# A change to a kernel

A Trainium2 kernel in raw Bass. Each change is traced through the code before it is run; then its result is given, and at the end why.

## The inputs

From the reference program:

~~~python
kernel_name = 'mk_seq_preln_d1_jaxref_r8_34f60e'
_drawn_inputs = setup_inputs
def setup_inputs(seed: int=0):
    np.random.seed(seed)
    _w = jnp.asarray
    def _L0_attn_setup():
        import jax, jax.numpy as jnp
        import numpy as np
        EPS = 1e-05
        NUM_HEADS = 16
        FEATURE_DIM = 16
        CHUNK = 64
        def _phi(x):
            f = x.shape[-1]
            return (x[..., :, None] * x[..., None, :]).reshape(*x.shape[:-1], f * f)
        key = jax.random.key(seed)
        ks = jax.random.split(key, 5)
        b, l, d = (4, 256, 128)
        h, f = (NUM_HEADS, FEATURE_DIM)
        hd = d // h
        scale = 0.02
        return {'hidden_states': jax.random.normal(ks[0], (b, l, d), jnp.float32), 'Wq': jax.random.normal(ks[1], (d, h * f), jnp.float32) * scale, 'Wk': jax.random.normal(ks[2], (d, h * f), jnp.float32) * scale, 'Wv': jax.random.normal(ks[3], (d, h * hd), jnp.float32) * scale, 'Wo': jax.random.normal(ks[4], (h * hd, d), jnp.float32) * scale}
    _L0_attn_in = _L0_attn_setup()
    def _L0_ffn_setup():
        import jax, jax.numpy as jnp
        import numpy as np
        B, S, D, E, K = (4, 256, 128, 8, 2)
        H = 4 * D
        key = jax.random.key(seed)
        ks = jax.random.split(key, 4)
        sc = lambda n: 1.0 / np.sqrt(n)
        return {'x': jax.random.normal(ks[0], (B, S, D), jnp.float32), 'gate_w': jax.random.normal(ks[1], (D, E), jnp.float32) * sc(D), 'gate_b': jnp.zeros((E,), jnp.float32), 'w1': jax.random.normal(ks[2], (E, D, H), jnp.float32) * sc(D), 'b1': jnp.zeros((E, H), jnp.float32), 'w2': jax.random.normal(ks[3], (E, H, D), jnp.float32) * sc(H), 'b2': jnp.zeros((E, D), jnp.float32)}
    _L0_ffn_in = _L0_ffn_setup()
    _d = {'L0_attn_hidden_states': _L0_attn_in['hidden_states'], 'L0_attn_Wq': _L0_attn_in['Wq'], 'L0_attn_Wk': _L0_attn_in['Wk'], 'L0_attn_Wv': _L0_attn_in['Wv'], 'L0_attn_Wo': _L0_attn_in['Wo'], 'L0_ffn_gate_w': _L0_ffn_in['gate_w'], 'L0_ffn_gate_b': _L0_ffn_in['gate_b'], 'L0_ffn_w1': _L0_ffn_in['w1'], 'L0_ffn_b1': _L0_ffn_in['b1'], 'L0_ffn_w2': _L0_ffn_in['w2'], 'L0_ffn_b2': _L0_ffn_in['b2']}
    _x0 = _d['L0_attn_hidden_states']
    _d['L0_attn_hidden_states'] = jax.random.normal(jax.random.fold_in(jax.random.key(seed), 1), (16, 256, 128), dtype=_x0.dtype)
    del _x0
    return _d
def setup_inputs(seed=0):
    import zlib
    import numpy as np
    out = dict(_drawn_inputs(seed))
    spreads = {'L0_ffn_gate_b': (0.0, 0.1), 'L0_ffn_b1': (0.0, 0.1), 'L0_ffn_b2': (0.0, 0.1)}
    factors = {}
    for name, (base, spread) in spreads.items():
        noise = np.random.default_rng([zlib.crc32(name.encode()), seed]).standard_normal(out[name].shape)
        drawn = base * np.exp(spread * noise) if base else spread * noise
        out[name] = jnp.asarray(drawn.astype(out[name].dtype))
    for name, factor in factors.items():
        out[name] = (out[name] * factor).astype(out[name].dtype)
    return out
~~~

## The kernel

This version passes the check below. Parts that the changes do not touch are left out, as marked.

~~~python
import math
import numpy as np
import concourse.bass as bass
from concourse import mybir
from contextlib import ExitStack
def after(engine, semaphore, count):
    if not (isinstance(count, int) and count <= 0):
        engine.wait_ge(semaphore, count)
def attention_moe_kernel(nc, x, Wq, Wk, Wv, Wo, gate_w, gate_b, w1, b1, w2, b2, out):
    fp32 = mybir.dt.float32
    bf16 = mybir.dt.bfloat16
    i32 = mybir.dt.int32
    ALU = mybir.AluOpType
    ACT = mybir.ActivationFunctionType
    AX = mybir.AxisListType
    NB, L, D = x.shape
    P = 128
    NTK = L // P
    H, F, HD = 16, 16, 8
    E, _, FF = w1.shape
    FC = FF // P
    TOK = NB * L
    LN_EPS = 1e-5
    ATT_EPS = 1e-5
    TINY = 1e-30
    Q_SCALE = float(F) ** -0.5
    HG = P // F
    NG = H // HG
    GROUPS = 4
    GH = H // GROUPS
    STRIP = 32
    SUB = 16
    SW = L + P
    PAIR = 2
    NP = NB // PAIR
    PT = PAIR * NTK
    DE = D + E
    ROWW = D + 3
    MEAN, FACTOR, IDCOL = D, D + 1, D + 2
    SHIFT = MEAN
    REGION = TOK + P
    PADDED = 3
    NOWHERE = TOK
    TILES = TOK // P + E - 1
    EARLY = NP - 2
    WAVE = EARLY * PT - (E - 1)
    LENGTH = (WAVE, TILES - WAVE)
    PACK, BITS = 8, 3
    WORDS = -(-max(LENGTH) // PACK)
    WIDE = WORDS * PACK
    XR, W1, Y, XWT = 20, 6, 10, 4
    region = nc.dram_tensor("expert_rows", (E * REGION + P, ROWW), fp32, kind="Internal").ap()
    ctx = ExitStack()
    with ctx:
        def sb(name, shape, dt=fp32):
            return ctx.enter_context(nc.sbuf_tensor(name, shape, dt))
        def sem(name):
            return ctx.enter_context(nc.semaphore(name))
# ... lines 59 to 72 left out
        before = sb("before", [P, P], bf16)
# ... lines 74 to 76 left out
        parity = sb("parity", [P, 2])
# ... lines 78 to 81 left out
        pad_rows = sb("pad_rows", [P, PADDED, ROWW])
# ... lines 83 to 96 left out
        k_sb = [[sb(f"k_sb{i}{r}", [P, NG * L]) for r in range(2)] for i in range(2)]
        v_ext = [sb(f"v_ext{i}", [P, NTK, 2, H // 2, STRIP]) for i in range(2)]
        scores = [sb(f"scores{g}", [P, GH, 3, P]) for g in range(GROUPS)]
        u_sb = sb("u_sb", [P, NG, L // STRIP, 2, SUB])
        den = sb("den", [P, NG * L // STRIP, 2])
        rden = sb("rden", [P, NG * L // STRIP, 2])
        o_sb = sb("o_sb", [P, L // STRIP, NG, 2, HD])
# ... lines 104 to 142 left out
        sc = ctx.enter_context(nc.psum_tensor("sc", [P, GH, 512], fp32))
        av, p5, p6, p7 = [ctx.enter_context(nc.psum_tensor(n, [P, 512], fp32)) for n in ("av", "p5", "p6", "p7")]
        projected = p7[:, 0:NTK * DE].rearrange("p (j d) -> p j d", j=NTK)
# ... lines 146 to 152 left out
        gate_in = sem("gate_in")
        bias_in = sem("bias_in")
        moe_w = sem("moe_w")
        pads_in = sem("pads_in")
        pool_const = sem("pool_const")
        pool_step = sem("pool_step")
        dve_const = sem("dve_const")
# ... lines 160 to 169 left out
        q_done = sem("q_done")
        k_done = sem("k_done")
        q_ready = sem("q_ready")
        k_ready = sem("k_ready")
        v_done = sem("v_done")
        v_ready = sem("v_ready")
        scored = sem("scored")
        squared = sem("squared")
        masked = sem("masked")
        av_done = sem("av_done")
        u_ready = sem("u_ready")
        den_step = sem("den_step")
# ... lines 182 to 214 left out
        y_out = [sem(f"y_out{i}") for i in range(Y)]
        ATTN_WEIGHTS = 2 * 16
        MOE_WEIGHTS = 3 * 16
        PADS = (REGION // (PADDED * P) + 1) * 16
        CORE, LATE, TAIL, LOGITS, CHOICE, SEND = 1, 2, 3, 4, 5, 6
        PERIODS = range(-1, NB + CORE)
        def of(p, lag):
            return p - lag if 0 <= p - lag < NB else None
        def pair_of(p, lag):
            return (p - lag) // PAIR if 0 <= p - lag < NB and (p - lag) % PAIR == 0 else None
        def ln1_count(b):
            return b + 1 if b < PAIR else b // PAIR + PAIR
        def of_pair(t, k):
            return t[:, PAIR * k:PAIR * k + PAIR]
        def flat(ap):
            return ap.rearrange("p b j -> p (b j)")
        def loaded(engine, table, most):
            return nc.values_load_multi_w_load_instructions(
                table, engines=[engine.engine], min_val=0, max_val=most,
                skip_runtime_bounds_check_because="the table's entries are clamped to that range")[1]
        def experts(engine, w):
            engine.wait_ge(table_ready[w], 1)
            words = loaded(engine, expert_i[w][0:1, :], E ** PACK - 1)
            return [(words[t // PACK] >> (BITS * (t % PACK))) & (E - 1) for t in range(LENGTH[w])]
        def written(engine, t):
            if t >= 0:
                engine.wait_ge(y_out[t % Y], 16 * (t // Y + 1))
        block = ctx.enter_context(nc.Block(no_gpsimd_drain=True))
        @block.sync
        def _(sp):
            def load_x(b):
                sp.dma_start(rows[:, b, :, 0:D], x[b].rearrange("(j p) d -> p j d", p=P)).then_inc(x_in[b], 16)
            load_x(0)
            sp.dma_start(wk_sb[:, :], Wk).then_inc(wk_in, 16)
            load_x(1)
            sp.dma_start(wq_sb[:, :], Wq).then_inc(attn_w, 16)
            sp.dma_start(gw_sb[:, :], gate_w).then_inc(gate_in, 16)
            sp.dma_start(wv_sb[:, 0:D], Wv).then_inc(attn_w, 16)
            by_half = Wo.rearrange("(g c x) n -> g c x n", g=NG, x=2 * HD)
            for c in range(GH):
                for g in range(NG):
                    at = STRIP * c + 2 * HD * g
                    sp.dma_start(wo_sb[at:at + 2 * HD, 0:D], by_half[g, c]).then_inc(wo_in, 16)
            for b in range(2, 6):
                load_x(b)
            sp.dma_start(gb_sb[:, :], gate_b.partition_broadcast(P)).then_inc(bias_in, 16)
            for b in range(6, NB):
                load_x(b)
            sp.dma_start(w2_sb[:, :].rearrange("p (e c n) -> p e c n", e=E, c=FC),
                         w2.rearrange("e (c f) n -> f e c n", c=FC)).then_inc(moe_w, 16)
            sp.dma_start(b1_rows[:, :], b1.rearrange("e (c f) -> (e c) f", f=P)).then_inc(moe_w, 16)
            sp.dma_start(b2_sb[:, :], b2.rearrange("e n -> (e n)").partition_broadcast(P)).then_inc(moe_w, 16)
            sp.wait_ge(pool_const, 1)
            regions = region[0:E * REGION, :].rearrange("(e r) w -> e r w", e=E)
            for lo in range(0, REGION, PADDED * P):
                sp.dma_start(regions[:, lo:lo + PADDED * P, :].rearrange("e (p k) w -> p e (k w)", p=P),
                             pad_rows[:, :, :].rearrange("p k w -> p (k w)").unsqueeze(1)
                             .broadcast_to([P, E, PADDED * ROWW])).then_inc(pads_in, 16)
            sp.dma_start(region[E * REGION:E * REGION + P, :], pad_rows[:, 0, :]).then_inc(pads_in, 16)
            def load_w1(t, e):
                after(sp, up_done, t - W1 + 1)
                sp.dma_start(w1_t[t % W1][:, :], w1[bass.ds(e, 1)].rearrange("e d n -> d (e n)")
                             ).then_inc(w1_in[t % W1], 16)
            def load_rows(t, row):
                written(sp, t - XR)
                sp.dma_start(xr[t % XR][:, :], region[bass.ds(row, P), :]).then_inc(xr_in[t % XR], 16)
            e = experts(sp, 0)
            row = loaded(sp, row_i[0][0:1, 0:WAVE], E * REGION)
            for t in range(4):
                load_w1(t, e[t])
            sp.wait_ge(rows_out[0], 16 * EARLY * PT)
            for t in range(WAVE):
                load_rows(t, row[t])
# ... lines 288 to 292 left out
            LEAD, SOME = 4, 4
            def places(t):
                t -= WAVE
                return loaded(sp, row_i[1][0:1, t:min(t + SOME, TILES - WAVE)], E * REGION)
            row = row + places(WAVE)
            sp.wait_ge(rows_out[1], 16 * (NP - EARLY) * PT)
            for t in range(WAVE, TILES):
                for n in range(WAVE if t == WAVE else t + LEAD - 1, min(t + LEAD, TILES)):
                    if n == len(row):
# ... lines 302 to 310 left out
        def _(act):
            def copy_gate():
                act.wait_ge(gate_step, 1)
                nc.scalar.copy(wv_sb[:, D:DE], av[:, 0:E]).then_inc(gate_made, 1)
                act.wait_ge(gate_step, 2)
                nc.scalar.copy(woT[:, :], p7[:, 0:D]).then_inc(gate_made, 1)
            def copy_gated_output():
                act.wait_ge(gate_step, 3)
                nc.scalar.copy(wo_sb[:, D:DE], av[:, 0:E]).then_inc(gate_made, 1)
            def square(b, g):
                act.wait_ge(scored, GROUPS * b + g + 1)
                after(act, av_done, GROUPS * (b - 1) + g + 1)
                nc.scalar.activation(scores[g][:, :, :, :].rearrange("p c a t -> p c (a t)"), sc[:, :, 0:SW],
                                     ACT.Square, scale=Q_SCALE).then_inc(squared, 1)
            def exponent(k):
                act.wait_ge(shifted_ready, k + 1)
                after(act, onehot_ready, k)
                nc.scalar.activation(expo[:, :, :], shifted[:, :, :], ACT.Exp).then_inc(expo_ready, 1)
            def copy_xnT(b):
                act.wait_ge(tn_done, b + 1)
                after(act, v_done, b - 1)
                nc.scalar.copy(xnT[b % 2][:, :], p6[:, 0:L]).then_inc(xnT_ready, 1)
            def copy_q(b):
                act.wait_ge(q_done, b + 1)
                after(act, scored, GROUPS * (b - 1))
                nc.scalar.copy(q_sb[b % 2][:, :], p6[:, :]).then_inc(q_ready, 1)
            copy_xnT(0)
            copy_q(0)
            copy_gate()
            for p in PERIODS:
                new, core, nxt = of(p, 0), of(p, CORE), of(p, -1)
                choice = pair_of(p, CHOICE)
                if choice is not None:
                    exponent(choice)
                if core is not None:
                    square(core, 0)
                if core == 0:
                    copy_gated_output()
                if new is not None and new > 0:
                    copy_q(new)
                if core is not None:
                    square(core, 1)
                if core is not None:
                    square(core, 2)
                if nxt is not None and nxt > 0:
                    copy_xnT(nxt)
                if core is not None:
                    square(core, 3)
                if p == NB:
                    exponent(NP - 2)
            def copy_xwT(t):
                act.wait_ge(xwt_done, t + 1)
                after(act, up_done, t - XWT + 1)
                nc.scalar.copy(xwT[t % XWT][:, :], xw_bank[:, 0:P]).then_inc(xwT_ready, 1)
            def normalise(t):
                act.wait_ge(xr_in[t % XR], 16 * (t // XR + 1))
                after(act, xwt_done, t - 1)
                nc.scalar.activation(xw[t % 2][:, :], xr[t % XR][:, 0:D], ACT.Identity, bias=xr[t % XR][:, MEAN:MEAN + 1],
                                     scale=xr[t % XR][:, FACTOR:FACTOR + 1]).then_inc(xw_ready, 1)
            def relu_low(t, e):
                act.wait_ge(up_done, t + 1)
                after(act, down_done, t - 1)
                for c in range(FC // 2):
                    ins = nc.scalar.activation(hT[t % 2][:, c * P:(c + 1) * P], up_bank[t % 2][0][:, c * P:(c + 1) * P],
                                               ACT.Relu, bias=b1_sb[:, bass.ds(e * FC + c, 1)])
                ins.then_inc(hT_low, 1)
            act.wait_ge(b1_done, 1)
            nc.scalar.copy(b1_sb[:, :], xw_bank[:, 0:E * FC]).then_inc(b1_ready, 1)
            e = experts(act, 0)
# ... lines 380 to 396 left out
        def _(pool):
# ... lines 398 to 416 left out
            def mask(b, g):
                pool.wait_ge(squared, GROUPS * b + g + 1)
                nc.gpsimd.affine_select(out=scores[g][:, :, 0:2, :], in_=scores[g][:, :, 0:2, :],
                                        compare_op=ALU.is_ge, fill=0.0, base=0,
                                        pattern=[[0, GH], [0, 2], [1, P]], channel_multiplier=-1).then_inc(masked, 1)
            def norm1_root(n, at):
                pool.wait_ge(ln1_stats, n)
                nc.gpsimd.tensor_scalar_add(ve1[:, at, :], mv1[:, at, :, 1], LN_EPS).then_inc(ln1_var, 1)
                pool.wait_ge(ln1_var, n)
                nc.gpsimd.tensor_tensor(rstd1[:, at, :], ve1[:, at, :], minus_half[:, 0:at.stop - at.start, :],
                                        ALU.pow).then_inc(ln1_rstd, 1)
            def norm2_root(k):
                pool.wait_ge(ln2_stats, PAIR * k + PAIR)
                nc.gpsimd.tensor_scalar_add(of_pair(ve2, k), of_pair(rows, k)[:, :, :, FACTOR],
                                            LN_EPS).then_inc(ln2_var, 1)
                pool.wait_ge(ln2_var, k + 1)
                nc.gpsimd.tensor_tensor(of_pair(rstd2, k), of_pair(ve2, k), minus_half[:, :, :],
                                        ALU.pow).then_inc(ln2_rstd, 1)
            def scatter(b):
                pool.wait_ge(slots_ready, b // PAIR + 1)
                if b == 0:
                    pool.wait_ge(pads_in, PADS)
                for j in range(NTK):
                    nc.gpsimd.indirect_dma_start(
                        out=region, out_offset=bass.IndirectOffsetOnAxis(ap=slot_i[:, b, j:j + 1], axis=0),
                        in_=rows[:, b, j, :], in_offset=None).then_inc(rows_out[b // (PAIR * EARLY)], 16)
            nc.gpsimd.memset(pad_rows[:, :, :], 0.0)
            nc.gpsimd.iota(rows[:, :, :, IDCOL].bitcast(i32), pattern=[[L, NB], [P, NTK]], base=0,
                           channel_multiplier=1).then_inc(pool_step, 1)
            pool.wait_ge(pool_step, 4)
            nc.gpsimd.memset(pad_rows[:, :, IDCOL].bitcast(i32), NOWHERE).then_inc(pool_const, 1)
            for b in range(PAIR):
                norm1_root(b + 1, slice(b, b + 1))
            def send_result(t):
                pool.wait_ge(y_ready, t + 1)
                nc.gpsimd.indirect_dma_start(
                    out=out.rearrange("b l d -> (b l) d"),
                    out_offset=bass.IndirectOffsetOnAxis(ap=xr[t % XR][:, IDCOL:IDCOL + 1].bitcast(i32), axis=0),
                    in_=y_sb[t % Y][:, :], in_offset=None,
                    bounds_check=TOK - 1, oob_is_err=False).then_inc(y_out[t % Y], 16)
# ... lines 457 to 485 left out
        def _(dve):
            def norm1_stats(batches, n):
                for b in batches:
                    dve.wait_ge(x_in[b], 16)
                    for j in range(NTK):
                        ins = nc.vector.bn_stats(stats1[:, b, j, :], rows[:, b, j, 0:D])
                ins.then_inc(ln1_step, 1)
                dve.wait_ge(ln1_step, n)
                for b in batches:
                    for j in range(NTK):
                        ins = nc.vector.bn_aggr(mv1[:, b, j, :], stats1[:, b, j, :])
                ins.then_inc(ln1_stats, 1)
            def norm1_apply(b):
                dve.wait_ge(ln1_rstd, ln1_count(b))
                after(dve, tn_done, b - 1)
                for j in range(NTK):
                    ins = nc.vector.tensor_scalar(xn[b % 2][:, j, :], rows[:, b, j, 0:D], mv1[:, b, j, 0:1],
                                                  rstd1[:, b, j:j + 1], ALU.subtract, ALU.mult)
                ins.then_inc(xn_ready, 1)
                nc.vector.tensor_tensor(std1[:, b, :], ve1[:, b, :], rstd1[:, b, :], ALU.mult)
# ... lines 506 to 513 left out
            dve.wait_ge(pool_step, 2)
            nc.vector.tensor_scalar_add(centre[:, :], ident[:, :], -1.0 / D).then_inc(dve_const, 1)
            for b in range(PAIR):
                norm1_stats((b,), b + 1)
# ... lines 518 to 521 left out
            nc.vector.memset(v_ext[0][:, :, :, :, :], 0.0)
            nc.vector.memset(onehot[:, :, :], 0.0).then_inc(dve_const, 1)
            nc.vector.memset(v_ext[1][:, :, :, :, :], 0.0).then_inc(dve_const, 1)
            dve.wait_ge(dve_const, 4)
            for i in range(2):
                for r in range(2):
                    last = nc.vector.memset(v_ext[i][:, :, r, :, SUB * r + HD:SUB * r + HD + 1], 1.0)
            last.then_inc(dve_const, 1)
            dve.wait_ge(dve_const, 5)
            def part_k(b):
                dve.wait_ge(k_done, b + 1)
                after(dve, scored, GROUPS * (b - 1))
                for r in range(2):
                    ins = nc.vector.tensor_scalar(k_sb[b % 2][r][:, :], p5[:, :], parity[:, r:r + 1], None, ALU.mult)
                ins.then_inc(k_ready, 1)
            def place_v(b):
                dve.wait_ge(v_done, b + 1)
                after(dve, av_done, GROUPS * (b - 1))
                for r in range(2):
                    nc.vector.tensor_copy(
                        v_ext[b % 2][:, :, r, :, SUB * r:SUB * r + HD],
                        projected[:, :, 0:D].rearrange("p j (x r d) -> p j x r d", r=2, d=HD)[:, :, :, r, :])
                nc.vector.tensor_tensor(raw_x[:, b, :, :], projected[:, :, D:DE],
                                        std1[:, b, :].unsqueeze(2).broadcast_to([P, NTK, E]),
                                        ALU.mult).then_inc(v_ready, 1)
            def spread(b):
                dve.wait_ge(av_done, GROUPS * (b + 1))
                nc.vector.transpose(u_sb[:, :, :, :, :].rearrange("p g n r w -> p (g n r w)"), av[:, :]).then_inc(u_ready, 1)
            def divide(b):
                dve.wait_ge(u_ready, b + 1)
                heads = u_sb[:, :, :, :, :].rearrange("p g n r w -> p (g n) r w")
                nc.vector.tensor_scalar_add(den[:, :, :], heads[:, :, :, HD], ATT_EPS).then_inc(den_step, 1)
                dve.wait_ge(den_step, 3 * b + 1)
                nc.vector.reciprocal(rden[:, :, :], den[:, :, :]).then_inc(den_step, 1)
                dve.wait_ge(den_step, 3 * b + 2)
                for g in range(NG):
                    half = slice(g * (L // STRIP), (g + 1) * (L // STRIP))
                    ins = nc.vector.tensor_tensor(o_sb[:, :, g, :, :], heads[:, half, :, 0:HD],
                                                  rden[:, half, :].unsqueeze(3).broadcast_to([P, L // STRIP, 2, HD]),
                                                  ALU.mult)
                ins.then_inc(den_step, 1)
                dve.wait_ge(den_step, 3 * b + 3)
                after(dve, wo_done, b)
                nc.vector.transpose(oT[:, :], o_sb[:, :, :, :, :].rearrange("p n g r d -> p (n g r d)")).then_inc(oT_ready, 1)
            def residual(b):
                dve.wait_ge(wo_done, b + 1)
                nc.vector.tensor_tensor(rows[:, b, :, 0:D], projected[:, :, 0:D], rows[:, b, :, 0:D], ALU.add)
                dve.wait_ge(v_ready, b + 1)
                nc.vector.tensor_tensor(raw[:, b, :, :], projected[:, :, D:DE], raw_x[:, b, :, :],
                                        ALU.add).then_inc(x2_ready, 1)
            def norm2_stats(b):
                dve.wait_ge(x2_ready, b + 1)
                for j in range(NTK):
                    ins = nc.vector.bn_stats(stats2[:, b, j, :], rows[:, b, j, 0:D])
                ins.then_inc(ln2_step, 1)
                dve.wait_ge(ln2_step, b + 1)
                for j in range(NTK):
                    ins = nc.vector.bn_aggr(rows[:, b, j, MEAN:FACTOR + 1], stats2[:, b, j, :])
                ins.then_inc(ln2_stats, 1)
            def wide(ap):
                return ap.unsqueeze(2).broadcast_to([P, PT, E])
            def shared(ap):
                return ap.unsqueeze(1).broadcast_to([P, PT, E])
            def logits_then(k, n, ins):
                ins.then_inc(logit_step, 1)
                dve.wait_ge(logit_step, 7 * k + n)
            def route_logits(k):
                def then(n, ins):
                    logits_then(k, n, ins)
# ... lines 591 to 598 left out
            def route_ahead(k):
                def then(n, ins):
                    logits_then(k, n, ins)
                then(4, nc.vector.tensor_tensor(gap[:, :, :, :], logit[:, :, :].unsqueeze(2).broadcast_to([P, PT, E, E]),
                                                logit[:, :, :].unsqueeze(3).broadcast_to([P, PT, E, E]), ALU.subtract))
                then(5, nc.vector.tensor_tensor(ahead[:, :, :, :], gap[:, :, :, :],
                                                ties[:, :, :].unsqueeze(1).broadcast_to([P, PT, E, E]), ALU.is_ge))
            def route_best(k):
                def then(n, ins):
                    logits_then(k, n, ins)
                then(6, nc.vector.reduce_sum(rank[:, :, :], ahead[:, :, :, :], AX.X))
                then(7, nc.vector.scalar_tensor_tensor(out=best[:, :, :], in0=rank[:, :, :], scalar=1.5,
                                                       in1=shared(number1[:, :]), op0=ALU.is_lt, op1=ALU.mult))
            def choice_then(k, n, ins):
                ins.then_inc(route_step, 1)
                dve.wait_ge(route_step, 5 * k + n)
            def route_sum(k):
                def then(n, ins):
                    choice_then(k, n, ins)
                dve.wait_ge(expo_ready, k + 1)
                then(1, nc.vector.reduce_sum(esum[:, :], expo[:, :, :], AX.X))
                then(2, nc.vector.reciprocal(rsum[:, :], esum[:, :]))
            def route_score(k):
                def then(n, ins):
                    choice_then(k, n, ins)
                then(3, nc.vector.tensor_tensor(score[:, :, :], expo[:, :, :], wide(rsum[:, :]), ALU.mult))
                then(4, nc.vector.scalar_tensor_tensor(out=key[:, :, :], in0=score[:, :, :], scalar=0.0,
                                                       in1=best[:, :, :], op0=ALU.is_gt, op1=ALU.mult))
                then(5, nc.vector.reduce_max(chosen[:, :], key[:, :, :], AX.X))
            def route_onehot(k):
                after(dve, prefix_done, k)
                nc.vector.tensor_tensor(onehot[:, PT:2 * PT, :], key[:, :, :], wide(chosen[:, :]),
                                        ALU.is_equal).then_inc(onehot_ready, 1)
                dve.wait_ge(onehot_ready, k + 1)
                nc.vector.tensor_tensor(picked[:, 0, :, :], onehot[:, PT:2 * PT, :], score[:, :, :], ALU.mult)
            def route_place(k):
                dve.wait_ge(prefix_done, k + 1)
                nc.vector.tensor_tensor(place[:, :, :], counted[:, 0:PT * E].rearrange("p (j e) -> p j e", j=PT),
                                        shared(base[:, :]), ALU.add).then_inc(place_step, 1)
                dve.wait_ge(place_step, 4 * k + 1)
                nc.vector.tensor_tensor(base[:, :], base[:, :], counted[:, PT * E:(PT + 1) * E],
                                        ALU.add).then_inc(counts_read, 1)
            def place_then(k, n, ins):
                ins.then_inc(place_step, 1)
                dve.wait_ge(place_step, 4 * k + n)
            def route_taken(k):
                def then(n, ins):
                    place_then(k, n, ins)
                then(2, nc.vector.tensor_tensor(picked[:, 1, :, :], onehot[:, PT:2 * PT, :], place[:, :, :], ALU.mult))
                then(3, nc.vector.reduce_sum(taken[:, :, :], picked[:, :, :, :], AX.X))
            def route_rows(k):
                def then(n, ins):
                    place_then(k, n, ins)
                then(4, nc.vector.tensor_tensor(of_pair(rows, k)[:, :, :, FACTOR],
                                                taken[:, 0, :].rearrange("p (b j) -> p b j", b=PAIR),
                                                of_pair(rstd2, k), ALU.mult))
                nc.vector.scalar_tensor_tensor(out=of_pair(rows, k)[:, :, :, SHIFT], in0=of_pair(rows, k)[:, :, :, MEAN],
                                               scalar=-1.0, in1=of_pair(rows, k)[:, :, :, FACTOR],
                                               op0=ALU.mult, op1=ALU.mult)
                nc.vector.scalar_tensor_tensor(out=flat(of_pair(slot_i, k)), in0=chosen[:, :], scalar=float(REGION),
                                               in1=taken[:, 1, :], op0=ALU.mult, op1=ALU.add).then_inc(slots_ready, 1)
            ts = [0]
            def tabled(ins):
                ts[0] += 1
                ins.then_inc(table_step, 1)
                dve.wait_ge(table_step, ts[0])
            def table_parts(bank):
                at, parts = 0, []
                for shape in ((E,), (E,), (E,), (E + 1,), (WIDE,), (WIDE, E), (WIDE,), (WORDS, PACK), (WORDS,), (WIDE,)):
                    n = math.prod(shape)
                    ap = bank[0:1, at:at + n]
                    parts.append(ap if len(shape) == 1 else ap.rearrange("p (a b) -> p a b", b=shape[1]))
                    at += n
                return parts
            def over_tiles(ap):
                return ap.unsqueeze(1).broadcast_to([1, WIDE, E])
            def whole(lacking):
                return (P - 1 if lacking else 0) / P - 0.5 + 0.5 / P
            def first_counts(parts):
                ntile, step = parts[0:2]
                dve.wait_ge(counts_read, EARLY)
                dve.wait_ge(q_ready, NB)
                tabled(nc.vector.tensor_scalar(ntile_i[:, :], base[0:1, :], 1.0 / P, REGION / P + whole(False),
                                               ALU.mult, ALU.add))
                tabled(nc.vector.tensor_copy(ntile, ntile_i[:, :]))
                nc.vector.tensor_scalar(step, ntile, -float(P), float(REGION), ALU.mult, ALU.add)
# ... lines 685 to 692 left out
            def tiles_before(parts):
                ntile, step, cum = parts[0:3]
                tabled(nc.vector.tensor_tensor(below[:, :, :], upto[:, :, :],
                                               ntile.unsqueeze(1).broadcast_to([1, E, E]), ALU.mult))
                tabled(nc.vector.reduce_sum(cum, below[:, :, :], AX.X))
            def tiles_passed(parts):
                step, cum, tile_e, skipped = parts[1], parts[2], parts[4], parts[5]
                tabled(nc.vector.tensor_tensor(passed[:, :, :], tile_no[:, :].unsqueeze(2).broadcast_to([1, WIDE, E]),
                                               over_tiles(cum), ALU.is_ge))
                nc.vector.reduce_sum(tile_e, passed[:, :, :], AX.X)
                tabled(nc.vector.tensor_tensor(skipped, passed[:, :, :], over_tiles(step), ALU.mult))
            def tiles_packed(parts):
                tile_e, skipped, skip, weighted = parts[4:8]
                nc.vector.reduce_sum(skip, skipped, AX.X)
                tabled(nc.vector.scalar_tensor_tensor(
                    out=weighted, in0=tile_e.rearrange("p (n k) -> p n k", n=WORDS), scalar=float(E - 1),
                    in1=powers[:, :].unsqueeze(1).broadcast_to([1, WORDS, PACK]), op0=ALU.min, op1=ALU.mult))
            def table_done(parts, w, at):
                skip, weighted, packed, t_row = parts[6:10]
                nc.vector.reduce_sum(packed, weighted, AX.X)
                tabled(nc.vector.tensor_tensor(t_row, skip, at[:, :], ALU.add))
                nc.vector.tensor_scalar(row_i[w][:, :], t_row, float(E * REGION), None, ALU.min)
                nc.vector.tensor_copy(expert_i[w][:, :], packed).then_inc(table_ready[w], 1)
            def first_left(parts):
                cum, had, first_b, more = parts[2], parts[3], parts[4][:, 0:1], parts[6][:, 0:E]
                rest = REGION / P + whole(True)
                tabled(nc.vector.tensor_scalar(upto_w[:, 1:E + 1], cum, float(WAVE), None, ALU.min))
                tabled(nc.vector.scalar_tensor_tensor(out=had[:, 0:E], in0=cum, scalar=float(WAVE), in1=upto_w[:, 0:E],
                                                      op0=ALU.min, op1=ALU.subtract))
                nc.vector.memset(had[:, E:E + 1], 0.0)
                nc.vector.tensor_scalar(first_b, had[:, 0:1], float(P), None, ALU.mult)
                tabled(nc.vector.tensor_scalar(less[:, :], had[:, 0:E], -1.0, rest, ALU.mult, ALU.add))
                tabled(nc.vector.tensor_tensor(more, had[:, 1:E + 1], less[:, :], ALU.add))
                nc.vector.tensor_scalar(step_b[:, :], more, float(P), REGION - P * rest, ALU.mult, ALU.add)
                nc.vector.tensor_tensor(tile_row_b[:, :], tile_row[:, :], first_b.broadcast_to([1, WIDE]),
                                        ALU.add).then_inc(left_ready, 1)
            first, second = table_parts(p6), table_parts(p7)
            for p in PERIODS:
# ... lines 731 to 735 left out
                    table_done(first, 0, tile_row)
                new, late, tail, nxt = of(p, 0), of(p, LATE), of(p, TAIL), of(p, -1)
                stats, logits, choice = pair_of(p, -4), pair_of(p, LOGITS), pair_of(p, CHOICE)
                if tail is not None:
                    residual(tail)
                    norm2_stats(tail)
                if choice is not None:
# ... lines 743 to 751 left out
                    first_left(first)
                if new is not None:
                    part_k(new)
                    place_v(new)
                if p == 0:
                    norm1_stats((2, 3), ln1_count(2))
                if choice is not None:
                    route_place(choice)
                    route_taken(choice)
                    route_rows(choice)
                if stats is not None:
                    norm1_stats((PAIR * stats, PAIR * stats + 1), ln1_count(PAIR * stats))
                if logits is not None:
                    if logits == 0:
                        dve.wait_ge(bias_in, 16)
# ... lines 767 to 777 left out
            def begin_y(t, e):
                written(dve, t - Y)
                nc.vector.tensor_tensor(y_sb[t % Y][:, :], xr[t % XR][:, 0:D], b2_sb[:, bass.ds(e * D, D)],
                                        ALU.add).then_inc(y_begun, 1)
            def end_y(t):
                dve.wait_ge(down_done, t + 1)
                dve.wait_ge(y_begun, t + 1)
                nc.vector.tensor_tensor(y_sb[t % Y][:, :], down_bank[t % 2][:, 0:D], y_sb[t % Y][:, :],
                                        ALU.add).then_inc(y_ready, 1)
# ... lines 787 to 837 left out
        def _(pe):
            def mm(o, l, r, start=True, stop=True):
                return nc.tensor.matmul(o, lhsT=l, rhs=r, start=start, stop=stop)
            def transpose(o, i):
                return nc.tensor.transpose(o, i, ident[:, :])
            def score_group(b, g):
                if g == 0:
                    pe.wait_ge(q_ready, b + 1)
                    pe.wait_ge(k_ready, b + 1)
                after(pe, squared, GROUPS * b + g)
                q, k, at = q_sb[b % 2], k_sb[b % 2][g % 2], (g // 2) * L
                for c in range(GH):
                    strip = slice(STRIP * c, STRIP * (c + 1))
                    mm(sc[:, c, P:SW], k[strip, at:at + P], q[strip, at:at + L])
                for c in range(GH):
                    strip = slice(STRIP * c, STRIP * (c + 1))
                    last = mm(sc[:, c, 0:P], k[strip, at + P:at + L], q[strip, at + P:at + L])
                last.then_inc(scored, 1)
            def weigh(b, g):
                gg, r = g // 2, g % 2
                pe.wait_ge(masked, GROUPS * b + g + 1)
                if g == 0:
                    pe.wait_ge(v_ready, b + 1)
                    after(pe, u_ready, b)
                    if b == 0:
# ... lines 863 to 867 left out
                for c in range(GH):
                    last = mm(av[STRIP * c:STRIP * (c + 1), half + P:half + L], v[:, 1, r, GH * gg + c, :],
                              scores[g][:, c, 0, :], start=False, stop=r == 1)
                last.then_inc(av_done, 1)
            def transpose_xn(b):
                pe.wait_ge(xn_ready, b + 1)
                after(pe, q_ready, b)
                for j in range(NTK):
                    last = transpose(p6[:, j * P:(j + 1) * P], xn[b % 2][:, j, :])
                last.then_inc(tn_done, 1)
            def project_q(b):
                pe.wait_ge(xnT_ready, b + 1)
                for g in range(NG):
                    last = mm(p6[:, g * L:(g + 1) * L], wq_sb[:, g * P:(g + 1) * P], xnT[b % 2][:, :])
                last.then_inc(q_done, 1)
            def project_k(b):
                after(pe, k_ready, b)
                for g in range(NG):
                    last = mm(p5[:, g * L:(g + 1) * L], wk_sb[:, g * P:(g + 1) * P], xnT[b % 2][:, :])
                last.then_inc(k_done, 1)
            def project_v(b):
                after(pe, x2_ready, b - 2)
                after(pe, v_ready, b)
                for j in range(NTK):
                    last = mm(projected[:, j, :], xnT[b % 2][:, j * P:(j + 1) * P], wv_sb[:, :])
                last.then_inc(v_done, 1)
            def project_o(b):
                pe.wait_ge(oT_ready, b + 1)
                after(pe, x2_ready, b)
                after(pe, v_ready, min(b + 3, NB))
                after(pe, counts_read, min((b + LATE - CHOICE) // PAIR, NP - 3) + 1)
                if b == 0:
                    pe.wait_ge(gate_made, 3)
                for j in range(NTK):
                    last = mm(projected[:, j, :], oT[:, j * P:(j + 1) * P], wo_sb[:, :])
                last.then_inc(wo_done, 1)
            def prefix(k):
                pe.wait_ge(onehot_ready, k + 1)
                pe.wait_ge(x2_ready, min(PAIR * k + CHOICE - TAIL + 1, NB) if k < NP - 2 else NB)
                mm(counted, before[:, :], onehot[:, PT:2 * PT + 1, :], stop=False)
                for n in range(1, PT + 1):
                    last = mm(counted, ones[:, :], onehot[:, PT - n:2 * PT + 1 - n, :], start=False, stop=n == PT)
                last.then_inc(prefix_done, 1)
            def centre_gate():
                pe.wait_ge(gate_in, 16)
                mm(av[:, 0:E], centre[:, :], gw_sb[:, :]).then_inc(gate_step, 1)
                pe.wait_ge(wo_in, GH * NG * 16)
                transpose(p7[:, 0:D], wo_sb[:, 0:D]).then_inc(gate_step, 1)
            def gate_output():
                pe.wait_ge(gate_made, 2)
                mm(av[:, 0:E], woT[:, :], wv_sb[:, D:DE]).then_inc(gate_step, 1)
# ... lines 919 to 957 left out
            def transpose_xw(t):
                pe.wait_ge(xw_ready, t + 1)
                after(pe, xwT_ready, t)
                transpose(xw_bank[:, 0:P], xw[t % 2][:, :]).then_inc(xwt_done, 1)
            def go_up(t):
                pe.wait_ge(w1_in[t % W1], 16 * (t // W1 + 1))
                pe.wait_ge(xwT_ready, t + 1)
                if t == 0:
                    pe.wait_ge(squared, GROUPS * NB)
                after(pe, hT_low, t - 1)
                after(pe, hT_high, t - 1)
# ... lines 969 to 973 left out
            def go_down(t, e):
                pe.wait_ge(hT_low, t + 1)
                pe.wait_ge(hT_high, t + 1)
                after(pe, y_ready, t - 1)
                if t == 0:
                    pe.wait_ge(u_ready, NB)
                if t == 1:
                    pe.wait_ge(k_ready, NB)
                for c in range(FC):
                    last = mm(down_bank[t % 2][:, 0:D], hT[t % 2][:, c * P:(c + 1) * P],
                              w2_sb[:, bass.ds(e * (FC * D) + c * D, D)], start=c == 0, stop=c == FC - 1)
                last.then_inc(down_done, 1)
# ... lines 986 to 1010 left out
_INS = ['L0_attn_hidden_states', 'L0_attn_Wq', 'L0_attn_Wk', 'L0_attn_Wv', 'L0_attn_Wo', 'L0_ffn_gate_w',
        'L0_ffn_gate_b', 'L0_ffn_w1', 'L0_ffn_b1', 'L0_ffn_w2', 'L0_ffn_b2']
def kernel(**inputs):
# ... lines 1014 to 1019 left out
    for name in _INS:
        a = _np.ascontiguousarray(inputs[name])
        arrays[f"in_{name}"] = a
        args.append(nc.dram_tensor(f"in_{name}", a.shape, _mybir.dt.from_np(a.dtype), kind="ExternalInput").ap())
    shape = inputs[_INS[0]].shape
    args.append(nc.dram_tensor("out_0", shape, _mybir.dt.float32, kind="ExternalOutput").ap())
# ... lines 1026 to 1029 left out
~~~

## The check

Each version is built for the chip and then run in the instruction-level simulator with its race detector on. The run must end, and the outputs must be finite and agree with the reference within bounds. A version can fail by a data race, a semaphore race, a deadlock, NaN or inf, wrong values, a read of memory that it has not written, or a refusal by the build. The simulator fills memory that was never written with NaN and refuses most reads of bytes that still belong to an earlier tile.

## Change 1, to the kernel above

~~~diff
--- before.py
+++ after.py
@@ -97,7 +97,7 @@
         k_sb = [[sb(f"k_sb{i}{r}", [P, NG * L]) for r in range(2)] for i in range(2)]
         v_ext = [sb(f"v_ext{i}", [P, NTK, 2, H // 2, STRIP]) for i in range(2)]
         scores = [sb(f"scores{g}", [P, GH, 3, P]) for g in range(GROUPS)]
-        u_sb = sb("u_sb", [P, NG, L // STRIP, 2, SUB])
+        u_sb = sb("u_sb", [P, L // STRIP, NG, 2, SUB])
         den = sb("den", [P, NG * L // STRIP, 2])
         rden = sb("rden", [P, NG * L // STRIP, 2])
         o_sb = sb("o_sb", [P, L // STRIP, NG, 2, HD])
@@ -153,7 +153,7 @@
         gate_in = sem("gate_in")
         bias_in = sem("bias_in")
         moe_w = sem("moe_w")
-        pads_in = sem("pads_in")
+        pads_in = [sem(f"pads_in{i}") for i in range(REGION // (PADDED * P) + 1)]
         pool_const = sem("pool_const")
         pool_step = sem("pool_step")
         dve_const = sem("dve_const")
@@ -170,9 +170,10 @@
         q_done = sem("q_done")
         k_done = sem("k_done")
         q_ready = sem("q_ready")
-        k_ready = sem("k_ready")
+        k_ready = [sem(f"k_ready{r}") for r in range(2)]
         v_done = sem("v_done")
         v_ready = sem("v_ready")
+        raw_ready = sem("raw_ready")
         scored = sem("scored")
         squared = sem("squared")
         masked = sem("masked")
@@ -215,7 +216,6 @@
         y_out = [sem(f"y_out{i}") for i in range(Y)]
         ATTN_WEIGHTS = 2 * 16
         MOE_WEIGHTS = 3 * 16
-        PADS = (REGION // (PADDED * P) + 1) * 16
         CORE, LATE, TAIL, LOGITS, CHOICE, SEND = 1, 2, 3, 4, 5, 6
         PERIODS = range(-1, NB + CORE)
         def of(p, lag):
@@ -266,11 +266,12 @@
             sp.dma_start(b2_sb[:, :], b2.rearrange("e n -> (e n)").partition_broadcast(P)).then_inc(moe_w, 16)
             sp.wait_ge(pool_const, 1)
             regions = region[0:E * REGION, :].rearrange("(e r) w -> e r w", e=E)
-            for lo in range(0, REGION, PADDED * P):
+            for i in range(REGION // (PADDED * P)):
+                lo = PADDED * P * i
                 sp.dma_start(regions[:, lo:lo + PADDED * P, :].rearrange("e (p k) w -> p e (k w)", p=P),
                              pad_rows[:, :, :].rearrange("p k w -> p (k w)").unsqueeze(1)
-                             .broadcast_to([P, E, PADDED * ROWW])).then_inc(pads_in, 16)
-            sp.dma_start(region[E * REGION:E * REGION + P, :], pad_rows[:, 0, :]).then_inc(pads_in, 16)
+                             .broadcast_to([P, E, PADDED * ROWW])).then_inc(pads_in[i], 16)
+            sp.dma_start(region[E * REGION:E * REGION + P, :], pad_rows[:, 0, :]).then_inc(pads_in[-1], 16)
             def load_w1(t, e):
                 after(sp, up_done, t - W1 + 1)
                 sp.dma_start(w1_t[t % W1][:, :], w1[bass.ds(e, 1)].rearrange("e d n -> d (e n)")
@@ -295,6 +296,8 @@
                 t -= WAVE
                 return loaded(sp, row_i[1][0:1, t:min(t + SOME, TILES - WAVE)], E * REGION)
             row = row + places(WAVE)
+            for padded in pads_in:
+                sp.wait_ge(padded, 16)
             sp.wait_ge(rows_out[1], 16 * (NP - EARLY) * PT)
             for t in range(WAVE, TILES):
                 for n in range(WAVE if t == WAVE else t + LEAD - 1, min(t + LEAD, TILES)):
@@ -334,28 +337,46 @@
                 act.wait_ge(q_done, b + 1)
                 after(act, scored, GROUPS * (b - 1))
                 nc.scalar.copy(q_sb[b % 2][:, :], p6[:, :]).then_inc(q_ready, 1)
+            def part_k(b):
+                act.wait_ge(k_done, b + 1)
+                after(act, scored, GROUPS * (b - 1))
+                nc.scalar.activation(k_sb[b % 2][0][:, :], p5[:, :], ACT.Copy, scale=parity[:, 0:1]).then_inc(k_ready[0], 1)
+            def place_v(b):
+                act.wait_ge(v_done, b + 1)
+                after(act, av_done, GROUPS * (b - 1))
+                for r in range(2):
+                    ins = nc.scalar.copy(
+                        v_ext[b % 2][:, :, r, :, SUB * r:SUB * r + HD],
+                        projected[:, :, 0:D].rearrange("p j (x r d) -> p j x r d", r=2, d=HD)[:, :, :, r, :])
+                ins.then_inc(v_ready, 1)
             copy_xnT(0)
+            act.wait_ge(dve_const, 5)
+            part_k(0)
             copy_q(0)
             copy_gate()
             for p in PERIODS:
                 new, core, nxt = of(p, 0), of(p, CORE), of(p, -1)
                 choice = pair_of(p, CHOICE)
+                if core is not None:
+                    square(core, 0)
                 if choice is not None:
                     exponent(choice)
-                if core is not None:
-                    square(core, 0)
                 if core == 0:
                     copy_gated_output()
+                    place_v(0)
                 if new is not None and new > 0:
                     copy_q(new)
                 if core is not None:
                     square(core, 1)
                 if core is not None:
                     square(core, 2)
+                if new is not None and new > 0:
+                    part_k(new)
+                    place_v(new)
+                if core is not None:
+                    square(core, 3)
                 if nxt is not None and nxt > 0:
                     copy_xnT(nxt)
-                if core is not None:
-                    square(core, 3)
                 if p == NB:
                     exponent(NP - 2)
             def copy_xwT(t):
@@ -434,8 +455,10 @@
                                         ALU.pow).then_inc(ln2_rstd, 1)
             def scatter(b):
                 pool.wait_ge(slots_ready, b // PAIR + 1)
-                if b == 0:
-                    pool.wait_ge(pads_in, PADS)
+                if b % PAIR == 0:
+                    reach = [min(-(-PT * P * k // (PADDED * P)), REGION // (PADDED * P)) for k in (b // PAIR, b // PAIR + 1)]
+                    for i in range(*reach):
+                        pool.wait_ge(pads_in[i], 16)
                 for j in range(NTK):
                     nc.gpsimd.indirect_dma_start(
                         out=region, out_offset=bass.IndirectOffsetOnAxis(ap=slot_i[:, b, j:j + 1], axis=0),
@@ -529,44 +552,35 @@
             last.then_inc(dve_const, 1)
             dve.wait_ge(dve_const, 5)
             def part_k(b):
-                dve.wait_ge(k_done, b + 1)
+                dve.wait_ge(k_ready[0], b + 1)
                 after(dve, scored, GROUPS * (b - 1))
-                for r in range(2):
-                    ins = nc.vector.tensor_scalar(k_sb[b % 2][r][:, :], p5[:, :], parity[:, r:r + 1], None, ALU.mult)
-                ins.then_inc(k_ready, 1)
-            def place_v(b):
-                dve.wait_ge(v_done, b + 1)
-                after(dve, av_done, GROUPS * (b - 1))
-                for r in range(2):
-                    nc.vector.tensor_copy(
-                        v_ext[b % 2][:, :, r, :, SUB * r:SUB * r + HD],
-                        projected[:, :, 0:D].rearrange("p j (x r d) -> p j x r d", r=2, d=HD)[:, :, :, r, :])
+                nc.vector.tensor_scalar(k_sb[b % 2][1][:, :], p5[:, :], parity[:, 1:2], None, ALU.mult).then_inc(k_ready[1], 1)
+            def gate_x(b):
+                dve.wait_ge(v_ready, b + 1)
                 nc.vector.tensor_tensor(raw_x[:, b, :, :], projected[:, :, D:DE],
                                         std1[:, b, :].unsqueeze(2).broadcast_to([P, NTK, E]),
-                                        ALU.mult).then_inc(v_ready, 1)
+                                        ALU.mult).then_inc(raw_ready, 1)
             def spread(b):
                 dve.wait_ge(av_done, GROUPS * (b + 1))
-                nc.vector.transpose(u_sb[:, :, :, :, :].rearrange("p g n r w -> p (g n r w)"), av[:, :]).then_inc(u_ready, 1)
+                nc.vector.transpose(u_sb[:, :, :, :, :].rearrange("p n g r w -> p g n (r w)"),
+                                    av[:, :].rearrange("p (g n w) -> p g n w", g=NG, w=STRIP)).then_inc(u_ready, 1)
             def divide(b):
                 dve.wait_ge(u_ready, b + 1)
-                heads = u_sb[:, :, :, :, :].rearrange("p g n r w -> p (g n) r w")
+                heads = u_sb[:, :, :, :, :].rearrange("p n g r w -> p (n g) r w")
                 nc.vector.tensor_scalar_add(den[:, :, :], heads[:, :, :, HD], ATT_EPS).then_inc(den_step, 1)
                 dve.wait_ge(den_step, 3 * b + 1)
                 nc.vector.reciprocal(rden[:, :, :], den[:, :, :]).then_inc(den_step, 1)
                 dve.wait_ge(den_step, 3 * b + 2)
-                for g in range(NG):
-                    half = slice(g * (L // STRIP), (g + 1) * (L // STRIP))
-                    ins = nc.vector.tensor_tensor(o_sb[:, :, g, :, :], heads[:, half, :, 0:HD],
-                                                  rden[:, half, :].unsqueeze(3).broadcast_to([P, L // STRIP, 2, HD]),
-                                                  ALU.mult)
-                ins.then_inc(den_step, 1)
+                nc.vector.tensor_tensor(o_sb[:, :, :, :, :].rearrange("p n g r d -> p (n g) r d"), heads[:, :, :, 0:HD],
+                                        rden[:, :, :].unsqueeze(3).broadcast_to([P, NG * L // STRIP, 2, HD]),
+                                        ALU.mult).then_inc(den_step, 1)
                 dve.wait_ge(den_step, 3 * b + 3)
                 after(dve, wo_done, b)
                 nc.vector.transpose(oT[:, :], o_sb[:, :, :, :, :].rearrange("p n g r d -> p (n g r d)")).then_inc(oT_ready, 1)
             def residual(b):
                 dve.wait_ge(wo_done, b + 1)
                 nc.vector.tensor_tensor(rows[:, b, :, 0:D], projected[:, :, 0:D], rows[:, b, :, 0:D], ALU.add)
-                dve.wait_ge(v_ready, b + 1)
+                dve.wait_ge(raw_ready, b + 1)
                 nc.vector.tensor_tensor(raw[:, b, :, :], projected[:, :, D:DE], raw_x[:, b, :, :],
                                         ALU.add).then_inc(x2_ready, 1)
             def norm2_stats(b):
@@ -736,6 +750,8 @@
                     table_done(first, 0, tile_row)
                 new, late, tail, nxt = of(p, 0), of(p, LATE), of(p, TAIL), of(p, -1)
                 stats, logits, choice = pair_of(p, -4), pair_of(p, LOGITS), pair_of(p, CHOICE)
+                if stats is not None and p > 0:
+                    norm1_stats((PAIR * stats, PAIR * stats + 1), ln1_count(PAIR * stats))
                 if tail is not None:
                     residual(tail)
                     norm2_stats(tail)
@@ -752,15 +768,14 @@
                     first_left(first)
                 if new is not None:
                     part_k(new)
-                    place_v(new)
+                    gate_x(new)
                 if p == 0:
                     norm1_stats((2, 3), ln1_count(2))
+                    norm1_stats((4, 5), ln1_count(4))
                 if choice is not None:
                     route_place(choice)
                     route_taken(choice)
                     route_rows(choice)
-                if stats is not None:
-                    norm1_stats((PAIR * stats, PAIR * stats + 1), ln1_count(PAIR * stats))
                 if logits is not None:
                     if logits == 0:
                         dve.wait_ge(bias_in, 16)
@@ -843,7 +858,8 @@
             def score_group(b, g):
                 if g == 0:
                     pe.wait_ge(q_ready, b + 1)
-                    pe.wait_ge(k_ready, b + 1)
+                if g < 2:
+                    pe.wait_ge(k_ready[g], b + 1)
                 after(pe, squared, GROUPS * b + g)
                 q, k, at = q_sb[b % 2], k_sb[b % 2][g % 2], (g // 2) * L
                 for c in range(GH):
@@ -881,20 +897,20 @@
                     last = mm(p6[:, g * L:(g + 1) * L], wq_sb[:, g * P:(g + 1) * P], xnT[b % 2][:, :])
                 last.then_inc(q_done, 1)
             def project_k(b):
-                after(pe, k_ready, b)
+                after(pe, k_ready[1], b)
                 for g in range(NG):
                     last = mm(p5[:, g * L:(g + 1) * L], wk_sb[:, g * P:(g + 1) * P], xnT[b % 2][:, :])
                 last.then_inc(k_done, 1)
             def project_v(b):
                 after(pe, x2_ready, b - 2)
-                after(pe, v_ready, b)
+                after(pe, raw_ready, b)
                 for j in range(NTK):
                     last = mm(projected[:, j, :], xnT[b % 2][:, j * P:(j + 1) * P], wv_sb[:, :])
                 last.then_inc(v_done, 1)
             def project_o(b):
                 pe.wait_ge(oT_ready, b + 1)
                 after(pe, x2_ready, b)
-                after(pe, v_ready, min(b + 3, NB))
+                after(pe, raw_ready, min(b + 3, NB))
                 after(pe, counts_read, min((b + LATE - CHOICE) // PAIR, NP - 3) + 1)
                 if b == 0:
                     pe.wait_ge(gate_made, 3)
@@ -978,7 +994,7 @@
                 if t == 0:
                     pe.wait_ge(u_ready, NB)
                 if t == 1:
-                    pe.wait_ge(k_ready, NB)
+                    pe.wait_ge(k_ready[1], NB)
                 for c in range(FC):
                     last = mm(down_bank[t % 2][:, 0:D], hT[t % 2][:, c * P:(c + 1) * P],
                               w2_sb[:, bass.ds(e * (FC * D) + c * D, D)], start=c == 0, stop=c == FC - 1)
~~~

### Trace

1. The hunks, in order.
- `u_sb` goes from (g n) to (n g) order, same size.
- `pads_in` becomes a list of semaphores.
- `k_ready` becomes two semaphores; `raw_ready` is added.
- `PADS` is removed.
- Pad DMA i increments `pads_in[i]`, the tail DMA `pads_in[-1]`.
- SP waits on all `pads_in` before the second wave only.
- ACT gains `part_k` (reads `p5`, writes `k_sb[.][0]`) and `place_v` (reads `p7`, writes `v_ext`); its order changes.
- `scatter` waits on a range of `pads_in` per pair.
- DVE: `part_k` keeps r=1, `gate_x` is new, `spread` and `divide` use the new layout, `residual` waits on `raw_ready`.
- `norm1_stats` for later pairs moves to the head of the period.
- PE waits are renamed in `score_group`, `project_k`, `project_v`, `project_o`, `go_down`.

2. Numbers. TOK=4096, REGION=4224, PADDED*P=384, so 11 chunks and 12 semaphores. NP=8, PT=4, EARLY=6, WAVE=24-7=17, TILES=39. Semaphore growth is 11+1+1=13, small against the 256 on the core, of which some are reserved.

3. Do the scatters land after their pads? Pair k can place rows below 512(k+1) in any expert region. `reach` is ceil(512k/384) capped at 11: 0,2,3,4,6,7,8,10,11. Pair 0 waits on chunks 0,1 (768 rows ≥ 512). Pair 2 reaches chunk 3 (1536 ≥ 1536). Pair 5 reaches chunk 7 (3072 ≥ 3072). Pair 7 reaches chunk 10 (4224). Every slot really written is covered. The operand is `out=region`, however, the whole tensor, with data-dependent offsets. At b=0 the pad DMAs 2 to 10 and the tail DMA have not been waited on by Pool. Whether the race detector counts the rows actually indexed or the declared extent, the Trainium skill does not say. By actual rows there is no conflict; the point stays open as a possible DRAM race.

4. First-wave row loads. `load_rows` follows `sp.wait_ge(rows_out[0], 16 * EARLY * PT)`, which carries Pool's waits on chunks 0 to 7, rows 0 to 3071. Can a first-wave tile read outside? `first_counts` uses `whole(False)`, full tiles only. At most 3072 tokens are placed, and at least 24-7=17=WAVE full tiles exist, so the clamp to `E * REGION` is not reached and the tail is not read. The second wave is behind `sp.wait_ge(padded, 16)` for all twelve. Each semaphore has one DMA, so 16 means landed.

5. `p5` readers. ACT `part_k` waits `k_done ≥ b+1`; DVE `part_k` waits `k_ready[0] ≥ b+1`, so the two engines never read the bank together. `project_k(b)` waits `k_ready[1] ≥ b`, which implies both reads of batch b-1. `score_group` g=0 takes `k_ready[0]`, g=1 takes `k_ready[1]`, and g=2,3 follow on PE. The writer of `parity` is left out; ACT has `act.wait_ge(dve_const, 5)` before its first use. A Copy with a `[P,1]` scale from SBUF and a PSUM input is a form ScalarE takes; the Trainium skill's page "ScalarE: Activation LUTs" lists pointer scale operands.

6. `p7` readers. `place_v(b)` waits `v_done ≥ b+1`, `gate_x(b)` waits `v_ready ≥ b+1`, and `project_v(b+1)` waits `raw_ready ≥ b+1`. `project_o(b)` waits `raw_ready ≥ min(b+3,16)`. The chain matmul, ACT read, DVE read, next matmul is serial. `v_ext` memsets are behind `dve_const ≥ 5`; the overwrite is behind `av_done ≥ 4(b-1)`.

7. Is there a cycle at the start? ACT order is `copy_xnT(0)`, `part_k(0)`, `copy_q(0)`, `copy_gate()`, nothing at p=-1, then at p=0 `copy_xnT(1)`, then at p=1 `square(0,0)`, `copy_gated_output()`, `place_v(0)`. DVE at p=0 runs `part_k(0)`, then `gate_x(0)` waits `v_ready ≥ 1`, which needs ACT at p=1. That needs `copy_xnT(1)` done (`tn_done ≥ 2`, hence `xn_ready ≥ 2` from `norm1_apply(1)`), and `scored ≥ 1`, `gate_step ≥ 3`, `v_done ≥ 1` from PE. PE's `project_k(1)` needs `k_ready[1] ≥ 1`, given before `gate_x(0)`. `project_v(1)` needs `raw_ready ≥ 1`; it would block if issued before `score_group(0,0)` or `gate_output`. The call of `norm1_apply` and PE's period loop (lines 919 to 957) are left out, so a cycle is neither shown nor excluded.

8. Steady state, p=5. ACT: `square(4,0)`, `copy_q(5)`, `square(4,1)`, `square(4,2)`, `part_k(5)`, `place_v(5)`, `square(4,3)`, `copy_xnT(6)`. If PE issues `transpose_xn(6)` before `score_group(4,3)`, it needs only `xn_ready` and `q_ready ≥ 6`. `project_q(6)` needs `xnT_ready ≥ 7`, given after `square(4,3)`; it belongs to the next period by the old order, where `square(core,0)` preceded `copy_q(new)`. `copy_xnT(b)` keeps `after(act, v_done, b - 1)`. `exponent` after `square(core,0)` delays `route_sum`; `prefix` on PE depends on it, and its place relative to `score_group(core,0)` is left out. At p=15 `part_k(15)` brings `k_ready[1]` to 16, meeting `go_down`'s wait at NB.

9. `std1` in `gate_x`: it is written by DVE in `norm1_apply` without an increment. The removed `place_v` waited `v_done`, which follows `xn_ready`, incremented before the `std1` write; the new wait `v_ready` implies `v_done`. No ordering is lost, and DVE increments that are later waited on lie between, such as `den_step` or `ln1_step`, depending on left-out lines.

10. `norm1_stats` counts. `pair_of(p,-4)` is (p+4)//2 for even p: p=0 gives pair 2. Old order at p=0: (2,3) with count 3, then (4,5) with count 4. New: the head call is skipped at p=0 and both are written out in that order. p=2 gives (6,7), count 5; p=10 gives (14,15), count 9. At p=-1, 3 is odd, None. `ln1_step` counts rise 1 to 9 in order.

11. Layout. `spread` reads `av` as [g, n, 32] and writes `u_sb` viewed "p g n (r w)"; each 32-column block stays contiguous and lands at (n, g). `heads` is then "(n g) r w", `den` index n*2+g, and `o_sb` viewed "(n g) r d" is its own order. Shapes: [128,16,2,8] for output, `heads[..., 0:HD]` and broadcast `rden`. Both SBUF inputs start at partition 0. The old code wrote `o_sb[:, n, g]` from `heads[g*8+n]`; the new one gives the same values. Whether the builder takes a 4-D transpose operand, the Trainium skill does not say.

12. Table use of `p6` and `p7`. `first_counts` waits `q_ready ≥ 16`; `copy_xnT(15)` precedes `copy_q(15)` on ACT, so `p6` is free. The second table in `p7` follows `gate_x(15)` on DVE, which follows ACT's last `place_v` through `v_ready`.

13. Weighing. No printed line gives a certain fault. Possible ones, in the order met: a build refusal of the permuted transpose, a start-up cycle through `gate_x(0)` that turns on left-out order, and a DRAM race report between the first scatter and later pad DMAs. The riskiest new access is the scatter into `region`; `pool.wait_ge(pads_in[i], 16)` over `reach` closes it for every row really indexed. The forecast is a pass, with moderate confidence.

Verdict before the run: it passes the check (chance of passing: 60 in 100).

### Result

The version passed the check. It also gave the right result on a Trainium2 chip.

## Why change 1 passed

A near version deadlocked:

~~~text
DeadlockException: Deadlock detected!
simulate(): machine quiescent with 41 timeline(s) still parked — deadlock:
  core 0 I-101: parked on SemWait { wait: SyncWait { sync_type: semaphore, id: 180, ant_name: Some("table_ready0"), wait_mode: sem_ge_imm, wait_value: Some(1), wait_reg: None }, receive_overhead_ns: 0 }
  core 0 I-2276: parked on SemWait { wait: SyncWait { sync_type: semaphore, id: 140, ant_name: Some("ln1_stats"), wait_mode: sem_ge_imm, wait_value: Some(3), wait_reg: None }, receive_overhead_ns: 35 }
[cut]
~~~

From that version to this one:

~~~diff
--- before.py
+++ after.py
@@ -751,5 +751,5 @@
                 new, late, tail, nxt = of(p, 0), of(p, LATE), of(p, TAIL), of(p, -1)
                 stats, logits, choice = pair_of(p, -4), pair_of(p, LOGITS), pair_of(p, CHOICE)
-                if stats is not None:
+                if stats is not None and p > 0:
                     norm1_stats((PAIR * stats, PAIR * stats + 1), ln1_count(PAIR * stats))
                 if tail is not None:
@@ -772,4 +772,5 @@
                 if p == 0:
                     norm1_stats((2, 3), ln1_count(2))
+                    norm1_stats((4, 5), ln1_count(4))
                 if choice is not None:
                     route_place(choice)
~~~

The fragile place was the order of `norm1_stats` calls on VectorE. Each call increments `ln1_step` once, then runs `dve.wait_ge(ln1_step, n)` before it increments `ln1_stats`. In the printed code only these calls raise `ln1_step`, so the rule, which comes from the code, is that the n-th call must carry a count of at most n.

The two start-up calls leave `ln1_step` at 2. At p=0, `pair_of(p, -4)` gives pair 2, batches (4, 5), and `ln1_count(4)` is 4.

The near version ran that call at the head of period 0, before `norm1_stats((2, 3), ln1_count(2))`. It raised `ln1_step` to 3 and waited for 4, which only a later instruction of its own queue could give. `ln1_stats` stayed at 2. The message fits: I-2276 is parked on `ln1_stats` at value 3, likely Pool's `norm1_root`, and I-101 on `table_ready0`, which VectorE gives much later. VectorE's own wait is not in the printed part. The same stall would hang a chip (not run).

The original kernel was protected by position: the general call stood after the `p == 0` call. This version skips the head call with `and p > 0` and writes `norm1_stats((4, 5), ln1_count(4))` after the (2, 3) call. Counts then run 1, 2, 3, 4, and 5 to 9 for p=2 to 10.

The trace in hindsight. Step 10 decided it: it ran the `ln1_step` counts 1 to 9 and saw the skip at p=0, without following what the unguarded call would do.

Step 3 stands: chunk 7 ends at row 8 × 384 = 3072. Step 8 is wrong in its list of ScalarE's calls at p=5: `pair_of(5, CHOICE)` is 0, so `exponent(0)` runs between `square(4,0)` and `copy_q(5)`, and the list leaves it out. The omission did not change the verdict.

Steps 5, 7, 8 and 9 rested partly on left-out lines and said so. The result settles the open doubts: the builder takes the permuted transpose, no start-up cycle forms through `gate_x(0)`, and no race is reported between the first scatter and the later pad DMAs. Step 13 ranked the scatter as riskiest; the near version broke at the statistics order.

To carry over. When a call that raises a count once and then waits on it, the count being raised only by such calls on its own engine, is moved within a loop, list the calls in their new issue order from the first one on, start-up and special-cased calls included, and check that the n-th call waits for no more than n.
